# A change to a kernel

A Trainium2 kernel in raw Bass. Each change is traced through the code before it is run; then its result is given, and at the end why.

## The inputs

From the reference program:

~~~python
kernel_name = 'mk_conv_seq_d2_conv_nchw128_r2_251faa'
~~~

The reference program's inputs, by name, type and shape:

~~~text
x: float32 [8, 64, 64, 64]
L0_conv_k_td: float32 [9, 64, 64]
L0_conv_k_dt: float32 [9, 64, 64]
L0_conv_k_lr: float32 [9, 64, 64]
L0_conv_k_rl: float32 [9, 64, 64]
L1_conv_w_fc1: float32 [16, 64]
L1_conv_ln1_w: float32 [16]
L1_conv_ln1_b: float32 [16]
L1_conv_w_fc2: float32 [1600, 16]
L1_conv_ln2_w: float32 [64]
L1_conv_ln2_b: float32 [64]
L1_conv_w_expand: float32 [256, 64]
L1_conv_w_shrink: float32 [64, 256]
L1_conv_grn_gamma: float32 [256]
L1_conv_grn_beta: float32 [256]
~~~

## The kernel

This version passes the check below. Parts that the changes do not touch are left out, as marked.

~~~python
import math
from contextlib import ExitStack
import concourse.bass as bass
from concourse import mybir
F32 = mybir.dt.float32
F32R = mybir.dt.float32r
BF16 = mybir.dt.bfloat16
ALU = mybir.AluOpType
ACT = mybir.ActivationFunctionType
AX = mybir.AxisListType
P = 128
B, C, H, W = 8, 64, 64, 64
TAPS = 9
REACH = 2
OFFSETS = 2 * REACH + 1
WP, HP = W // 2, H // 2
# ... lines 17 to 19 left out
ROWS_A_LOAD = 4
SLOTS = 4
# ... lines 22 to 24 left out
K = 5
KD = 3
CR, CE = C // 4, 4 * C
HALVES = CE // P
EPS = 1e-6
T_GROUP = P // CR
T_GROUPS = -(-K * K // T_GROUP)
UNITS = 2 * B
ROWS = HP // 2
UCOLS = ROWS * W
CROWS = ROWS // 2
COLS = CROWS * W
SUBS = 2
STAT_COLS = UCOLS // 4 // SUBS
XW, XJ = W + K - 1, HP + 2
PE_TAPS = [(1, s) for s in range(K)]
DVE_TAPS = [("cross", 0), ("cross", 1), ("cross", 3), ("cross", 4), ("up", 0), ("up", 4), ("down", 0), ("down", 4),
            ("down", 3), ("cross", 2)]
# ... lines 43 to 48 stand in the diff
        ctx.enter_context(nc.allow_non_contiguous_dma(reason="small parameters and rows of images"))
        psum = ctx.enter_context(nc.psum_tensor("psum", [P, 8, 512], F32))
        bank = [psum[:, i, :] for i in range(8)]
        def sb(name, shape, dt=F32):
            return ctx.enter_context(nc.sbuf_tensor(name, shape, dt))
        kept = dict(
            x=sb("x", [P, B, HP, W]),
            ident=sb("ident", [P, P]),
            ident_half=sb("ident_half", [P, C]),
            centre=sb("centre", [P, 2, C]),
            line_sum=sb("line_sum", [P, B, HP]),
            pick=sb("pick", [P, 32 + SUBS - 1]),
            mean_ce=sb("mean_ce", [P, 1]),
            fc1_t=sb("fc1_t", [P, CR]),
            ln1_wb=sb("ln1_wb", [B, 2, CR]),
            fc2_t=sb("fc2_t", [P, T_GROUPS, P]),
            own_t=sb("own_t", [P, T_GROUP]),
# ... lines 66 to 74 left out
def scans(nc, bank, kept, x, kernels, fc1, ln1_w, ln1_b, fc2, ln2_w, ln2_b,
# ... lines 76 to 80 left out
    with ExitStack() as ctx:
        def sb(name, shape, dt=F32):
            return ctx.enter_context(nc.sbuf_tensor(name, shape, dt))
        def sem(name):
            return ctx.enter_context(nc.semaphore(name))
        by_h = sb("by_h", [P, B, W, HP])
        stage = sb("stage", [P, STAGES, BG, ROWS_A_LOAD, W])
# ... lines 88 to 94 left out
        fc2_in = sb("fc2_in", [P, K * K * CR])
# ... lines 96 to 121 left out
        counts = [H, H - 1, W, W - 1]
        first = [sum(counts[:s]) for s in range(4)]
# ... lines 124 to 147 left out
        def _(sp):
            def load(n):
                for g in range(2):
                    sp.dma_start(
# ... lines 152 to 154 left out
            def load_taps(s):
                k = kernels[s].rearrange("t i o -> i t o")
                for pi in range(2):
                    for po in range(2):
                        lo = pi - po
                        d0 = 1 if lo < 0 else 0
                        n = OFFSETS - abs(lo)
                        t0 = lo + 2 * d0
                        sp.dma_start(taps[C * pi:C * pi + C, s, d0:d0 + n, po, :],
                                     k[:, t0:t0 + 2 * n - 1:2, :]).then_inc(taps_loaded[s], 16)
            load(0)
            sp.wait_ge(taps_zero, 1)
# ... lines 167 to 172 left out
            sp.dma_start(fc1_in[:, 0, :], fc1).then_inc(params, 16)
            sp.dma_start(fc1_in[:, 1, :], fc1).then_inc(params, 16)
            for h in range(2):
                sp.dma_start(fc2_in[C * h:C * h + C, :],
                             fc2.rearrange("(c t) r -> c (t r)", t=K * K)).then_inc(params, 16)
                sp.dma_start(expand_in[:, :, h, :],
                             expand.rearrange("(m o) c -> o m c", m=HALVES)).then_inc(params, 16)
                sp.dma_start(ln2[C * h:C * h + C, 0:1],
                             ln2_w.rearrange("(c a) -> c a", a=1)).then_inc(params, 16)
                sp.dma_start(ln2[C * h:C * h + C, 1:2],
                             ln2_b.rearrange("(c a) -> c a", a=1)).then_inc(params, 16)
            sp.dma_start(shrink_in[:, :], shrink).then_inc(params, 16)
            sp.dma_start(kept["gamma"][:, :], gamma.rearrange("(m o) -> o m", m=HALVES)).then_inc(params, 16)
            sp.dma_start(kept["beta"][:, :], beta.rearrange("(m o) -> o m", m=HALVES)).then_inc(params, 16)
            for i, v in enumerate((ln1_w, ln1_b)):
                sp.dma_start(kept["ln1_wb"][:, i, :],
                             v.rearrange("(a r) -> a r", a=1).to_broadcast([B, CR])).then_inc(params, 16)
            for n in range(STAGES, LOADS):
                sp.wait_ge(x_spread, 4 * (n - STAGES + 1))
                load(n)
        @block.gpsimd
        def _(pool):
# ... lines 195 to 228 left out
            pool.tensor_copy(line_sum, line(3, W - 1)).then_inc(summed, 1)
# ... lines 230 to 232 left out
        def _(act):
            def spread(i, n, part):
                g, p, v = part // 2, part % 2, n % STAGES
                load = STAGES * i + n
                rows = (by_w[:, :, ROWS_A_LOAD * load:ROWS_A_LOAD * (load + 1), :] if isinstance(i, int) else
# ... lines 238 to 240 left out
                act.activation(
                    rows[C * p:C * p + C, BG * g:BG * g + BG, :, :].rearrange("c b h i -> c b (h i)"),
                    stage[C * g:C * g + C, v, :, :, :]
                    .rearrange("c b h (i p) -> c b (h i) p", p=2)[:, :, :, p],
                    ACT.Copy).then_inc(x_spread, 1)
            def turn(r, j, hp, count):
                if count is not None:
                    act.wait_ge(line_done, count)
                for p in range(2):
# ... lines 250 to 254 left out
                    src = (by_w[C * p:C * p + C, :, r, :] if isinstance(r, int) else
                           by_w[C * p:C * p + C, :, bass.ds(r, 1), :].rearrange("c b a i -> c b (a i)"))
                    act.activation(dst, src, ACT.Copy).then_inc(turned, 1)
            def split_taps(s):
                act.wait_ge(taps_loaded[s], 64)
                act.activation(taps_hi[:, s, :, :], taps[:, s, :, :, :].rearrange("p d o c -> p d (o c)"),
                               ACT.Copy).then_inc(later_high, 1)
# ... lines 262 to 284 left out
            act.activation(kept["fc1_t"][:, :], prep_ps[1][:, HALVES * C:HALVES * C + CR], ACT.Copy, scale=1.0 / (H * W))
            act.activation(kept["shrink_t"][:, :, :],
                           prep_ps[1][:, 0:HALVES * C].rearrange("p (m c) -> p m c", m=HALVES), ACT.Copy)
            act.activation(kept["expand_t"][:, :, :],
                           prep_ps[0][:, 0:HALVES * P].rearrange("p (m o) -> p m o", m=HALVES), ACT.Copy)
            n = T_GROUPS - 1
            act.activation(kept["fc2_t"][:, 0:n, :], prep_ps[2][:, 0:n * P].rearrange("k (g c) -> k g c", c=P), ACT.Copy)
            act.activation(kept["fc2_t"][0:CR, n, :], prep_ps[2][0:CR, n * P:(n + 1) * P], ACT.Copy)
            act.wait_ge(line_done, first[3])
            act.activation(kept_line(3, W - 1), line(3, W - 1), ACT.Copy)
        @block.vector
        def _(dve):
            dve.memset(taps[0:C, :, 0, 1, :], 0.0)
            dve.memset(taps[C:P, :, OFFSETS - 1, 0, :], 0.0).then_inc(taps_zero, 1)
            for t in (line_hi, line_lo):
                dve.memset(t[:, 0, :, :].bitcast(F32), 0.0)
                for i0 in (0, REACH + WP):
                    last = dve.memset(t[:, 1:SLOTS, :, i0:i0 + REACH].bitcast(F32), 0.0)
            last.then_inc(line_zero, 1)
# ... lines 304 to 314 left out
            def prepare_constants():
# ... lines 316 to 319 left out
                dve.tensor_tensor(kept["ident_half"][:, :], ident[:, 0:C], ident[:, C:P], ALU.add)
# ... lines 321 to 380 left out
        def _(pe):
# ... lines 382 to 414 left out
            def prepare():
# ... lines 416 to 424 left out
                for g in range(T_GROUPS):
                    n = min(P, K * K * CR - g * P)
# ... lines 427 to 429 left out
            pe.wait_ge(taps_ready, 1)
            scan(0)
            pe.wait_ge(taps_ready, 2)
            scan(1)
            prepare()
            pe.wait_ge(taps_ready, 3)
            pe.wait_ge(line_zero, 2)
            scan(2)
            pe.wait_ge(taps_ready, 4)
            scan(3)
def block_two(nc, psum, kept, out):
    x = kept["x"]
    conv_ps, exp_ps, out_ps, stat_ps = psum[:, 0:4, :], psum[:, 4:6, :], psum[:, 6, :], psum[:, 7, :]
    acc = conv_ps.rearrange("p (u c) (j w) -> p u (c j) w", u=2, w=W)
    with ExitStack() as ctx:
        def sb(name, shape, dt=F32):
# ... lines 446 to 453 stand in the diff
        EXP_SETS = 2
        LAST = UNITS - 1
        FREE_CONV = 4 * (LAST - 2)
        RESP_STEPS = 5
        x_hi = sb("x_hi", [P, 2, ROWS, XW], F32R)
        x_lo = sb("x_lo", [P, 2, ROWS, XW], F32R)
        dyn_hi = sb("dyn_hi", [P, 2, len(PE_TAPS), 2, C], F32R)
        dyn_lo = sb("dyn_lo", [P, 2, len(PE_TAPS), 2, C], F32R)
        crossed = sb("crossed", [P, 2, ROWS, W])
        prod = sb("prod", [P, PART_STEPS, ROWS, W])
        part = sb("part", [P, 2, ROWS, W])
        spread = part[:, 0, :, :].rearrange("p j w -> p (j w)").rearrange("p (g k c) -> p g k c", k=SUBS, c=P)
        last_wide = prod[:, :, :, :].rearrange("p (m h) j w -> p m h (j w)", m=HALVES)
        inner = sb("inner", [P, INNERS, ROWS, W])
        squares = sb("squares", [P, UCOLS])
        mean_sq = sb("mean_sq", [P, STAT_COLS])
# ... lines 470 to 472 left out
        rstd_wide = sb("rstd_wide", [P, UCOLS])
        normed = sb("normed", [P, UCOLS])
        dump = sb("dump", [P, 2 * UCOLS], BF16)
        wide = sb("wide", [P, HALVES, 2, WIDE, UCOLS])
        energy = sb("energy", [P, HALVES, 3])
        resp = sb("resp", [P, 6, HALVES])
        shrink_now = sb("shrink_now", [P, HALVES, C])
        expand_w = sb("expand_w", [P, HALVES, P])
        expand_bias = sb("expand_bias", [P, HALVES])
        out_bias = sb("out_bias", [P, 1])
        eps_col = sb("eps_col", [P, 1])
        pooled = sb("pooled", [P, B])
        hid = sb("hid", [B, 3, CR])
        hid_each = squares[0:B, 0:T_GROUP * CR].rearrange("b (t r) -> b t r", t=T_GROUP)
        hid_stat = sb("hid_stat", [B, 4])
        hid_own = squares[:, 256:256 + T_GROUP * B].rearrange("p (t b) -> p t b", t=T_GROUP)
# ... lines 489 to 494 stand in the diff
        pads = sem("pads")
        weights_mm = sem("weights_mm")
        weights_ready = sem("weights_ready")
        chain = sem("chain")
        pooled_ready = sem("pooled_ready")
        hid_var = sem("hid_var")
        hid_sd = sem("hid_sd")
        hid_ready = sem("hid_ready")
# ... lines 503 to 508 stand in the diff
        dyn_first = sem("dyn_first")
        dyn_ready = sem("dyn_ready")
        crossed_loaded = [sem(f"crossed_loaded{i}") for i in range(2)]
        conv_done = sem("conv_done")
        tap_step = sem("tap_step")
        prod_ready = sem("prod_ready")
        part_step = sem("part_step")
        squared = sem("squared")
        stats_done = sem("stats_done")
        mean_squared = sem("mean_squared")
        var_step = sem("var_step")
        std_ready = sem("std_ready")
        rstd_ready = sem("rstd_ready")
        rstd_stored = [sem(f"rstd_stored{i}") for i in range(2)]
        rstd_spread = sem("rstd_spread")
        spread_made = sem("spread_made")
# ... lines 525 to 536 left out
        SLOTS_RUN = range(-1, UNITS)
        def place(u, kind, col):
            b, h = u // 2, u % 2
            dw = col - 2
            w0, w1 = max(0, -dw), min(W, W - dw)
            j0, j1 = ROWS * h, ROWS * (h + 1)
            if kind == "up":
                lo = max(j0, 1)
                return (x[:, b, lo - 1:j1 - 1, w0 + dw:w1 + dw], slice(lo - j0, ROWS), slice(w0, w1),
                        tap_all[:, col, b:b + 1])
            if kind == "down":
                hi = min(j1, HP - 1)
                return (x[:, b, j0 + 1:hi + 1, w0 + dw:w1 + dw], slice(0, hi - j0), slice(w0, w1),
                        tap_all[:, (K - 1) * K + col, b:b + 1])
            return crossed[:, h, :, w0 + dw:w1 + dw], slice(0, ROWS), slice(w0, w1), tap_cross[:, col, b:b + 1]
# ... lines 552 to 555 left out
            if k < 2 * (LAST - 3):
                return out_ps
            return psum[:, (6, 7, 2, 6, 4, 5, 0, 1)[k - 2 * (LAST - 3)], :]
        gamma_ps = stat_ps[:, 2 * STAT_COLS + 4:2 * STAT_COLS + 4 + HALVES]
        factor_ps = stat_ps[:, 2 * STAT_COLS + 8:2 * STAT_COLS + 8 + HALVES]
        def grown(u):
            return wide[:, :, :, u % WIDE, :] if u < LAST else last_wide
        last_shrink = var[:, :].rearrange("p (m c) -> p m c", m=HALVES)
        late_normed = crossed[:, 0, :, :].rearrange("p j w -> p (j w)")
        def normed_of(u):
            return normed[:, :] if u < LAST - 1 else late_normed if u == LAST - 1 else squares[:, :]
        def resp_col(b):
            return stat_ps[:, 2 * STAT_COLS:2 * STAT_COLS + 1] if b < B - 1 else psum[:, 3, 0:1]
        block = ctx.enter_context(nc.Block())
        @block.sync
        def _(sp):
            o = out.rearrange("b c (j p) w -> b p c j w", p=2)
# ... lines 573 to 579 stand in the diff
                sp.dma_start(crossed[C:P, h, 0:hi - ROWS * h - 1, :],
                             x[0:C, b, ROWS * h + 1:hi, :]).then_inc(crossed_loaded[h], 16)
            def store(u):
                b, j = u // 2, ROWS * (u % 2)
                sp.wait_ge(finished, 2 * (u + 1))
                for p in range(2):
                    sp.dma_start(o[b, p][:, j:j + ROWS, :], x[C * p:C * p + C, b, j:j + ROWS, :]).then_inc(stored, 16)
            def store_chunk(u, c):
                b, j = u // 2, ROWS * (u % 2) + CROWS * c
                sp.wait_ge(finished, 2 * u + c + 1)
                for p in range(2):
                    sp.dma_start(o[b, p][:, j:j + CROWS, :], x[C * p:C * p + C, b, j:j + CROWS, :]).then_inc(stored, 16)
            def spread_rstd(u):
                sp.wait_ge(rstd_ready, u + 1)
                if u > 1:
                    sp.wait_ge(rstd_spread, 32 * (u - 1))
                sp.dma_start(rstd_dram[u % 2], rstd[:, u % 2, :]).then_inc(rstd_stored[u % 2], 16)
                sp.wait_ge(rstd_stored[u % 2], 16 * (u // 2 + 1))
                if u > 0:
                    sp.wait_ge(normed_ready, u)
                rows = rstd_dram[u % 2].rearrange("(g q) n -> g (q n)", g=4)
                for h in range(2):
                    mine = rows[:, SUBS * h * STAT_COLS:SUBS * (h + 1) * STAT_COLS].rearrange("(a g) n -> a g n", a=1)
                    sp.dma_start(rstd_wide[C * h:C * h + C, :].rearrange("p (g n) -> p g n", g=4),
                                 mine.to_broadcast([C, 4, SUBS * STAT_COLS])).then_inc(rstd_spread, 16)
            cross(0)
            for s in SLOTS_RUN:
                if s - 1 in range(UNITS):
# ... lines 608 to 610 left out
                if s + 2 < UNITS:
                    cross(s + 2)
            for u in range(LAST - 4, LAST - 1):
                store(u)
            for u in range(LAST - 1, UNITS):
                for c in range(2):
                    store_chunk(u, c)
            sp.wait_ge(stored, 32 * (UNITS + 2))
        @block.gpsimd
        def _(pool):
            for t in (x_hi, x_lo):
                for w in (0, W + 2):
                    pool.memset(t[:, :, :, w:w + 2].bitcast(F32), 0.0)
            pool.memset(eps_col[:, :], EPS).then_inc(pads, 1)
            def split_high(u):
                pool.wait_ge(conv_done, 2 * (u - 1))
                pool.tensor_copy(x_hi[:, u % 2, :, 2:2 + W],
                                 x[:, u // 2, ROWS * (u % 2):ROWS * (u % 2 + 1), :]).then_inc(xhi_ready, 1)
            def split_low(u):
                pool.wait_ge(xhi_ready, u + 1)
                pool.tensor_tensor(x_lo[:, u % 2, :, 2:2 + W], x[:, u // 2, ROWS * (u % 2):ROWS * (u % 2 + 1), :],
                                   x_hi[:, u % 2, :, 2:2 + W].bitcast(F32), ALU.subtract).then_inc(xlo_ready, 1)
            def add_part(u, rows, cols, other):
# ... lines 634 to 643 stand in the diff
                diagonal = kept["ident_half"][:, :].rearrange("p (a c) -> p a c", a=1).to_broadcast(shape)
                if b >= 2:
                    pool.wait_ge(conv_done, 4 * (b - 1))
                for t, full in ((tap_hi, dyn_hi), (tap_lo, dyn_lo)):
                    t = t[:, b, :, :].bitcast(F32).rearrange("p t (o a) -> p (t o) a", a=1).to_broadcast(shape)
                    last = pool.tensor_tensor(full[:, b % 2, :, :, :].rearrange("p t o c -> p (t o) c"),
                                              diagonal, t, ALU.mult)
                last.then_inc(dyn_ready, 1)
            def norm(u):
                pool.wait_ge(rstd_spread, 32 * (u + 1))
                if 0 < u < LAST - 1:
                    pool.wait_ge(exp_done, 4 * u)
                image = inner[:, u % INNERS, :, :].rearrange("p j w -> p (j w)")
                pool.tensor_tensor(normed_of(u), image, rstd_wide[:, :], ALU.mult).then_inc(normed_ready, 1)
# ... lines 658 to 664 stand in the diff
                                     row.to_broadcast([P, 4, 2, C])).then_inc(spread_made, 1)
            for s in range(UNITS):
# ... lines 667 to 673 stand in the diff
                    split_low(s + 2)
                if s % 2 == 0 and s // 2 + 1 < B:
                    make_dyn(s // 2 + 1)
            make_spread()
            norm(LAST - 1)
        @block.scalar
        def _(act):
            def split_high(u):
# ... lines 682 to 699 stand in the diff
                               ACT.Square).then_inc(squared, 1)
            def square_mean(u):
                act.wait_ge(stats_done, u + 1)
                act.activation(mean_sq[:, :], stat_ps[:, 0:STAT_COLS], ACT.Square).then_inc(mean_squared, 1)
            def root(u):
                act.wait_ge(var_step, VAR_STEPS * (u + 1))
                if u > 0:
                    act.wait_ge(rstd_ready, u)
                act.activation(std[:, :], var[:, :], ACT.Sqrt, bias=eps_col[:, :]).then_inc(std_ready, 1)
            def root_energy(b):
                act.wait_ge(energy_summed, b + 1)
                if b > 0:
                    act.wait_ge(resp_step, RESP_STEPS * b)
                act.activation(resp[:, 1, :], resp[:, 0, :], ACT.Sqrt).then_inc(resp_root, 1)
            def gelu(u, m, c):
                act.wait_ge(exp_done, 4 * u + 2 * m + c + 1)
                if m == 0 and WIDE <= u < LAST:
                    act.wait_ge(out_done, 2 * (u - WIDE) + c + 1)
# ... lines 718 to 732 left out
            act.activation(hid_stat[:, 2:3], hid_stat[:, 1:2], ACT.Sqrt, bias=eps_col[0:B, :],
                           scale=1.0 / CR).then_inc(hid_sd, 1)
            split_high(0)
            split_high(1)
            act.wait_ge(weights_mm, 1)
            act.activation(expand_w[:, :, :], exp_ps[:, 0, 0:HALVES * P].rearrange("p (m o) -> p m o", m=HALVES), ACT.Copy)
            act.activation(expand_bias[:, :], exp_ps[:, 1, 0:HALVES], ACT.Copy)
            act.activation(out_bias[:, :], exp_ps[:, 1, HALVES:HALVES + 1], ACT.Copy).then_inc(weights_ready, 1)
            act.wait_ge(taps_known, 1)
            for s in SLOTS_RUN:
                w, e, n = s - 1, s - 2, s - 3
                if n in range(UNITS):
                    add_squares(n, 1)
                if w in range(UNITS):
                    square(w)
                if s + 1 < UNITS:
                    product(s + 1, 0)
                if w in range(UNITS):
                    square_mean(w)
# ... lines 752 to 764 stand in the diff
            square_mean(LAST)
            root_energy(B - 2)
            root(LAST)
            for i in range(4):
                gelu(LAST - 1, i // 2, i % 2)
                if i == 1:
                    add_squares(LAST - 1, 0)
            for i in range(4):
                gelu(LAST, i // 2, i % 2)
            root_energy(B - 1)
        @block.vector
        def _(dve):
            n_chain = [0]
            def link(ins):
                n_chain[0] += 1
                ins.then_inc(chain, 1)
                dve.wait_ge(chain, n_chain[0])
            def split_low(u):
                dve.wait_ge(xhi_ready, u + 1)
                dve.tensor_tensor(x_lo[:, u, :, 2:2 + W], x[:, 0, ROWS * u:ROWS * (u + 1), :],
                                  x_hi[:, u, :, 2:2 + W].bitcast(F32), ALU.subtract).then_inc(xlo_first, 1)
            def make_dyn():
                shape = [P, 2 * len(PE_TAPS), C]
                diagonal = kept["ident_half"][:, :].rearrange("p (a c) -> p a c", a=1).to_broadcast(shape)
                for t, full, ready in ((tap_hi, dyn_hi, dyn_first), (tap_lo, dyn_lo, dyn_ready)):
                    t = t[:, 0, :, :].bitcast(F32).rearrange("p t (o a) -> p (t o) a", a=1).to_broadcast(shape)
# ... lines 791 to 811 stand in the diff
                dve.scalar_tensor_tensor(out=here, in0=src, scalar=weight, in1=here, op0=ALU.mult,
                                         op1=ALU.add).then_inc(tap_step, 1)
            def second_chunk():
                dve.wait_ge(crossed_loaded[0], 32)
                src, rows, cols, weight = place(0, *DVE_TAPS[-1])
# ... lines 817 to 832 stand in the diff
                link(dve.scalar_tensor_tensor(out=second, in0=second, scalar=1.0, in1=acc[:, 0, CROWS:ROWS, :],
                                              op0=ALU.mult, op1=ALU.add))
                dve.scalar_tensor_tensor(out=inner[:, 0, 0:CROWS, :], in0=part[:, 0, 0:CROWS, :], scalar=1.0,
                                         in1=acc[:, 0, 0:CROWS, :], op0=ALU.mult, op1=ALU.add).then_inc(tap_step, 1)
            def make_var(u):
                dve.wait_ge(mean_squared, u + 1)
                if u > 0:
                    dve.wait_ge(std_ready, u)
                squares_mean = stat_ps[:, STAT_COLS:2 * STAT_COLS]
                dve.tensor_tensor(var[:, :], squares_mean, mean_sq[:, :], ALU.subtract).then_inc(var_step, 1)
                dve.wait_ge(var_step, VAR_STEPS * u + 1)
                dve.scalar_tensor_tensor(out=var[:, :], in0=var[:, :], scalar=0.0, in1=squares_mean, op0=ALU.max,
                                         op1=ALU.min).then_inc(var_step, 1)
            def make_rstd(u):
                dve.wait_ge(std_ready, u + 1)
                if u > 1:
                    dve.wait_ge(rstd_stored[u % 2], 16 * (u // 2))
                dve.reciprocal(rstd[:, u % 2, :], std[:, :]).then_inc(rstd_ready, 1)
            def norm(c):
                dve.wait_ge(wide_done, c + 1)
                dve.tensor_tensor(squares[:, c * COLS:(c + 1) * COLS],
                                  inner[:, LAST % INNERS, c * CROWS:(c + 1) * CROWS, :].rearrange("p j w -> p (j w)"),
# ... lines 855 to 877 left out
                dve.wait_ge(resp_step, n + 2)
                gamma, factor = (gamma_ps, factor_ps) if b < B - 1 else (kept["gamma"][:, :], resp[:, 5, :])
                dve.scalar_tensor_tensor(out=resp[:, 4, :], in0=resp[:, 1, :], scalar=resp[:, 3, 0:1],
                                         in1=gamma, op0=ALU.mult, op1=ALU.mult).then_inc(resp_step, 1)
                dve.wait_ge(resp_step, n + 3)
                dve.tensor_scalar(factor, resp[:, 4, :], 1.0, None, ALU.add).then_inc(resp_step, 1)
                dve.wait_ge(resp_step, n + 4)
                shape = [P, HALVES, C]
                dve.tensor_tensor(shrink_now[:, :, :] if b < B - 1 else last_shrink, kept["shrink_t"][:, :, :],
                                  factor.rearrange("p (m a) -> p m a", a=1).to_broadcast(shape),
                                  ALU.mult).then_inc(resp_step, 1)
            def finish(u, c):
                k = 2 * u + c
                b, j = u // 2, ROWS * (u % 2) + CROWS * c
                dve.wait_ge(out_done, k + 1)
                here = x[:, b, j:j + CROWS, :].rearrange("p j w -> p (j w)")
# ... lines 894 to 899 stand in the diff
            link(dve.memset(crossed[C:P, 1, ROWS - 1, :], 0.0))
            dve.wait_ge(pool_mm, 1)
            link(dve.tensor_reduce(hid_stat[:, 0:1], out_ps[0:B, 0:CR], AX.X, ALU.add))
            link(dve.tensor_scalar(hid_stat[:, 0:1], hid_stat[:, 0:1], 1.0 / CR, None, ALU.mult))
            link(dve.tensor_scalar(hid[:, 0, :], out_ps[0:B, 0:CR], hid_stat[:, 0:1], None, ALU.subtract))
            dve.tensor_tensor_reduce(hid[:, 1, :], hid[:, 0, :], hid[:, 0, :], 1.0, 0.0, ALU.mult, ALU.add,
                                     hid_stat[:, 1:2]).then_inc(hid_var, 1)
            dve.wait_ge(hid_sd, 1)
            link(dve.reciprocal(hid_stat[:, 3:4], hid_stat[:, 2:3]))
            link(dve.scalar_tensor_tensor(out=hid[:, 2, :], in0=hid[:, 0, :], scalar=hid_stat[:, 3:4],
                                          in1=kept["ln1_wb"][:, 0, :], op0=ALU.mult, op1=ALU.mult))
            shape = [B, T_GROUP, CR]
            dve.tensor_tensor(hid_each[:, :, :], hid[:, 2:3, :].to_broadcast(shape),
                              kept["ln1_wb"][:, 1:2, :].to_broadcast(shape), ALU.add).then_inc(hid_ready, 1)
            dve.wait_ge(pool_mm, 2)
            shape = [P, T_GROUP, B]
# ... lines 916 to 922 left out
            link(dve.tensor_copy(tap_all[:, :, :].rearrange("p t b -> p (t b)"), stat_ps[:, 0:K * K * B]))
            for pi in range(2):
                half = slice(C * pi, C * pi + C)
                for po in range(2):
                    row = pi - po + 2
                    last = dve.tensor_copy(tap[half, :, :, po].rearrange("p b s -> p s b"),
                                           tap_all[half, row * K:(row + 1) * K, :])
            link(last)
            link(dve.tensor_copy(tap_hi[:, :, :, :], tap[:, :, :, :]))
            link(dve.tensor_tensor(tap_lo[:, :, :, :], tap[:, :, :, :], tap_hi[:, :, :, :].bitcast(F32), ALU.subtract))
            make_dyn()
            dve.tensor_copy(tap_cross[0:C, :, :], tap_all[0:C, K:2 * K, :])
            link(dve.tensor_copy(tap_cross[C:P, :, :], tap_all[C:P, 3 * K:4 * K, :]))
            dve.sem_inc(taps_known, 1)
            second_chunk()
            for s in SLOTS_RUN:
                w, n, v = s - 1, s - 3, s - 5
# ... lines 940 to 946 stand in the diff
                if v >= 0:
                    finish(v, 0)
                take(2)
                if n in range(UNITS) and n % 2 == 1:
                    sum_energy(n // 2)
                if w in range(UNITS):
                    make_var(w)
                take(1)
                if w in range(UNITS):
                    make_rstd(w)
                take(1)
                if v >= 0:
                    finish(v, 1)
# ... lines 960 to 966 stand in the diff
            make_var(LAST)
            make_rstd(LAST)
            finish(LAST - 4, 1)
            respond(B - 2)
            norm(0)
            norm(1)
            add_squares(LAST - 1, 1)
            finish(LAST - 3, 0)
            add_squares(LAST, 0)
            add_squares_chunk(0)
            add_squares_chunk(1)
            sum_energy(B - 1)
            respond(B - 1)
            finish(LAST - 3, 1)
            for u in (LAST - 2, LAST - 1, LAST):
                for c in range(2):
                    finish(u, c)
        @block.tensor
        def _(pe):
# ... lines 986 to 996 left out
                                       kept["beta"][:, m:m + 1], start=(m == 0), stop=(m == HALVES - 1))
                mm.then_inc(weights_mm, 1)
            pe.wait_ge(hid_ready, 1)
            pe.matmul(out_ps[:, 2 * CR:2 * CR + B],
                      hid_each[:, :, :].rearrange("b t r -> b (t r)"),
                      kept["ident"][0:B, 0:B], start=True, stop=True).then_inc(pool_mm, 1)
            pe.wait_ge(own_ready, 1)
            for g in range(T_GROUPS):
                n = min(T_GROUP, K * K - T_GROUP * g)
                mm = pe.matmul(stat_ps[:, g * T_GROUP * B:(g * T_GROUP + n) * B], kept["fc2_t"][0:n * CR, g, :],
                               hid_own[0:n * CR, 0:n, :].rearrange("k t b -> k (t b)"), start=True, stop=True)
            mm.then_inc(pool_mm, 1)
            fold_weights()
            PIECES = 3
            def convolve(u, piece):
                b = u // 2
# ... lines 1013 to 1019 stand in the diff
                        pe.wait_ge(xlo_first, u + 1)
                    if u == 0:
                        pe.wait_ge(dyn_first, 1)
                    elif u % 2 == 0:
                        pe.wait_ge(dyn_ready, b + 1)
                products = [(n, part) for n in range(len(PE_TAPS)) for part in range(3)]
                per = len(products) // PIECES
                for n, part in products[per * piece:per * (piece + 1)]:
                    _, col = PE_TAPS[n]
                    if (u, c, n, part) == (0, 0, 0, 2):
                        pe.wait_ge(dyn_ready, 1)
                    weight, image = ((dyn_hi, x_hi), (dyn_hi, x_lo), (dyn_lo, x_hi))[part]
# ... lines 1032 to 1037 stand in the diff
                pe.wait_ge(squared, u + 1)
                if u > 0:
                    pe.wait_ge(var_step, VAR_STEPS * u)
                flat = inner[:, u % INNERS, :, :].rearrange("p j w -> p (j w)")
                for n, image in enumerate((flat, squares)):
                    for k in range(SUBS):
                        for g in range(4):
                            at = (g * SUBS + k) * STAT_COLS
                            mm = pe.matmul(stat_ps[32 * g:32 * g + 32, n * STAT_COLS:(n + 1) * STAT_COLS],
                                           kept["pick"][:, SUBS - 1 - k:SUBS - 1 - k + 32],
                                           image[:, at:at + STAT_COLS], start=(k == 0), stop=(k == SUBS - 1))
                mm.then_inc(stats_done, 1)
            def widen(c):
# ... lines 1051 to 1057 stand in the diff
                        mm = pe.matmul(psum[:, 2 + c, at:at + STAT_COLS], spread[:, 2 * c + g, k, :], rstd[:, LAST % 2, :],
                                       start=True, stop=True)
                mm.then_inc(wide_done, 1)
            def expand(u, m, c):
                e = 4 * u + 2 * m + c
                if e == 0:
                    pe.wait_ge(weights_ready, 1)
# ... lines 1065 to 1071 stand in the diff
                    pe.wait_ge(gelu_done, e - EXP_SETS + 1)
                for hp in range(2):
                    half = slice(C * hp, C * hp + C)
                    mm = pe.matmul(exp_set(e)[:, hp, :], expand_w[half, m, :], normed_of(u)[half, c * COLS:(c + 1) * COLS],
                                   start=True, stop=True)
                mm.then_inc(exp_done, 1)
            def respond(b):
                pe.wait_ge(resp_root, b + 1)
                if b == B - 2:
                    pe.wait_ge(var_step, VAR_STEPS * UNITS)
                if b > 0:
                    pe.wait_ge(resp_step, RESP_STEPS * b)
                for m in range(HALVES):
                    mm = pe.matmul(resp_col(b), kept["mean_ce"][:, :].to_broadcast([P, P]), resp[:, 1, m:m + 1],
                                   start=(m == 0), stop=(m == HALVES - 1))
                mm.then_inc(resp_mean, 1)
            def shrink(u, c):
# ... lines 1089 to 1102 left out
            for s in SLOTS_RUN:
                u, w, e, n, v = s + 1, s - 1, s - 2, s - 3, s - 5
                def conv(piece):
                    if u < UNITS:
                        convolve(u, piece)
                def at_e(m, c):
                    if e in range(UNITS):
# ... lines 1110 to 1116 left out
                if w in range(UNITS):
# ... lines 1118 to 1123 left out
                if n in range(UNITS) and n % 2 == 1:
# ... lines 1125 to 1171 left out
~~~

## The check

Each version is built for the chip and then run in the instruction-level simulator with its race detector on. The run must end, and the outputs must be finite and agree with the reference within bounds. A version can fail by a data race, a semaphore race, a deadlock, NaN or inf, wrong values, a read of memory that it has not written, or a refusal by the build. The simulator fills memory that was never written with NaN and refuses most reads of bytes that still belong to an earlier tile. The race detector takes semaphore waits and drains, with what follows from them, as order. Queue order serves between TensorE's matmuls and transposes, except in the row-tile case below; on another engine it does not order a compute instruction's write after an earlier compute instruction's read, whatever the distance. It also counts as data races, when nothing orders them, two engines on one PSUM bank and 32-partition quadrant, reads included; two matmuls from different row tiles of one tiling mode into one bank and quadrant; and two Pool instructions in which different Q7 cores both read or both write the same 16 partitions, the cores being counted from each operand's start partition. A wait on an engine's compute instruction covers its earlier compute instructions. Most reads of SBUF or PSUM bytes last written under another tensor's name are refused, padding included.

## Change 1, to the kernel above

~~~diff
--- before.py
+++ after.py
@@ -43,6 +43,17 @@
 MIDDLE = [("down", 2), ("up", 2)]
 SIDES = [("up", 1), ("down", 1), ("up", 3)]
 ACT_TAPS = [MIDDLE + SIDES, MIDDLE[::-1] + SIDES]
+EXTRA, EXTRA_COL = (2, 3, 4), 3
+def dve_taps(u):
+    return [t for t in DVE_TAPS if u not in EXTRA or t not in (("cross", EXTRA_COL), ("down", EXTRA_COL))]
+def act_taps(u):
+    return [t for t in ACT_TAPS[u % 2] if u not in EXTRA or t != ("up", EXTRA_COL)]
+def taps_end(u):
+    return sum(len(dve_taps(i)) + 1 for i in range(u + 1))
+def prods_end(u):
+    return sum(len(act_taps(i)) for i in range(u + 1))
+def parts_end(u):
+    return sum(len(act_taps(i)) - 1 for i in range(u + 1))
 def build(nc, x, k_td, k_dt, k_lr, k_rl, fc1, ln1_w, ln1_b, fc2, ln2_w, ln2_b,
           expand, shrink, gamma, beta, out):
     with ExitStack() as ctx:
@@ -446,8 +457,7 @@
             return ctx.enter_context(nc.sbuf_tensor(name, shape, dt))
         def sem(name):
             return ctx.enter_context(nc.semaphore(name))
-        N_DVE, N_ACT = len(DVE_TAPS) + 1, len(ACT_TAPS[0])
-        PART_STEPS = N_ACT - 1
+        PART_STEPS = len(ACT_TAPS[0]) - 1
         VAR_STEPS = 2
         WIDE = 3
         INNERS = 2
@@ -489,6 +499,8 @@
         tap_all = sb("tap_all", [P, K * K, B])
         tap_cross = sb("tap_cross", [P, K, B])
         tap = sb("tap", [P, B, len(PE_TAPS), 2])
+        tap_far = sb("tap_far", [P, 2, 2, 2])
+        far = wide[:, 0, 0, WIDE - 1, 0:4 * P].rearrange("p (b t o c) -> p b t o c", b=2, t=2, o=2)
         tap_hi = sb("tap_hi", [P, B, len(PE_TAPS), 2], F32R)
         tap_lo = sb("tap_lo", [P, B, len(PE_TAPS), 2], F32R)
         rstd_dram = nc.dram_tensor("rstd_dram", [2, P, STAT_COLS], F32, kind="Internal").ap()
@@ -503,6 +515,8 @@
         own_ready = sem("own_ready")
         pool_mm = sem("pool_mm")
         taps_known = sem("taps_known")
+        far_taps = sem("far_taps")
+        far_ready = sem("far_ready")
         xhi_ready = sem("xhi_ready")
         xlo_first = sem("xlo_first")
         xlo_ready = sem("xlo_ready")
@@ -573,7 +587,7 @@
             def cross(u):
                 b, h = u // 2, u % 2
                 if u >= 2:
-                    sp.wait_ge(tap_step, N_DVE * (u - 1))
+                    sp.wait_ge(tap_step, taps_end(u - 2))
                 lo, hi = max(ROWS * h - 1, 0), min(ROWS * (h + 1) + 1, HP)
                 sp.dma_start(crossed[0:C, h, ROWS - (ROWS * (h + 1) - 1 - lo):ROWS, :],
                              x[C:P, b, lo:ROWS * (h + 1) - 1, :]).then_inc(crossed_loaded[h], 16)
@@ -634,10 +648,10 @@
                 dst = part[:, u % 2, rows, cols]
                 pool.tensor_tensor(dst, dst, other, ALU.add).then_inc(part_step, 1)
             def add_product(u, n):
-                _, rows, cols, _ = place(u, *ACT_TAPS[u % 2][n])
-                pool.wait_ge(prod_ready, N_ACT * u + n + 1)
+                _, rows, cols, _ = place(u, *act_taps(u)[n])
+                pool.wait_ge(prod_ready, prods_end(u - 1) + n + 1)
                 if u + n > 1:
-                    pool.wait_ge(part_step, PART_STEPS * u + n - 1)
+                    pool.wait_ge(part_step, parts_end(u - 1) + n - 1)
                 add_part(u, rows, cols, prod[:, n - 1, rows, cols])
             def make_dyn(b):
                 shape = [P, 2 * len(PE_TAPS), C]
@@ -658,7 +672,7 @@
             pool.wait_ge(taps_known, 1)
             pool.wait_ge(dyn_ready, 1)
             def make_spread():
-                pool.wait_ge(tap_step, N_DVE * LAST)
+                pool.wait_ge(tap_step, taps_end(LAST - 1))
                 for k in range(SUBS):
                     row = kept["ident"][:, :].rearrange("p (g h k a) -> p g h k a", g=4, k=SUBS, a=1)[:, :, 0:2, k, :]
                     pool.tensor_copy(spread[:, :, k, :].rearrange("p g (h c) -> p g h c", c=C),
@@ -667,7 +681,7 @@
                 e = s - 2
                 if e >= 0:
                     norm(e)
-                for n in range(1, N_ACT):
+                for n in range(1, len(act_taps(s))):
                     add_product(s, n)
                 if s + 2 < UNITS:
                     split_high(s + 2)
@@ -682,18 +696,32 @@
                 act.activation(x_hi[:, u % 2, :, 2:2 + W], x[:, u // 2, ROWS * (u % 2):ROWS * (u % 2 + 1), :],
                                ACT.Copy).then_inc(xhi_ready, 1)
             def product(u, n):
-                src, rows, cols, weight = place(u, *ACT_TAPS[u % 2][n])
+                src, rows, cols, weight = place(u, *act_taps(u)[n])
                 if n == 0:
                     if u > 1:
-                        act.wait_ge(tap_step, N_DVE * (u - 1))
+                        act.wait_ge(tap_step, taps_end(u - 2))
                     dst = part[:, u % 2, rows, cols]
                 else:
                     if u >= 1:
-                        act.wait_ge(part_step, PART_STEPS * (u - 1) + n)
+                        act.wait_ge(part_step, parts_end(u - 2) + min(n, len(act_taps(u - 1)) - 1))
                     dst = prod[:, n - 1, rows, cols]
                 act.activation(dst, src, ACT.Copy, scale=weight).then_inc(prod_ready, 1)
+            def make_far():
+                copies = [(pi, po, t, row) for pi in range(2) for po in range(2)
+                          for t, row in enumerate((pi - po, pi - po + 4)) if row in range(K)]
+                act.wait_ge(far_taps, 1)
+                for pi, po, t, row in copies:
+                    act.activation(tap_far[C * pi:C * pi + C, :, t, po],
+                                   tap_all[C * pi:C * pi + C, row * K + EXTRA_COL, 1:3], ACT.Copy).then_inc(far_taps, 1)
+                act.wait_ge(far_taps, len(copies) + 1)
+                for b in range(2):
+                    for t in range(2):
+                        for o in range(2):
+                            last = act.activation(far[:, b, t, o, :], kept["ident_half"][:, :], ACT.Copy,
+                                                  scale=tap_far[:, b, t, o:o + 1])
+                last.then_inc(far_ready, 1)
             def square(u):
-                act.wait_ge(tap_step, N_DVE * (u + 1))
+                act.wait_ge(tap_step, taps_end(u))
                 if u > 0:
                     act.wait_ge(stats_done, u)
                 act.activation(squares[:, :], inner[:, u % INNERS, :, :].rearrange("p j w -> p (j w)"),
@@ -752,13 +780,15 @@
                     root(w)
                 if n in range(UNITS) and n % 2 == 1:
                     root_energy(n // 2)
+                if s == 0:
+                    make_far()
                 for i, between in enumerate(((1, 2), (), (3, 4), ())):
                     if e in range(UNITS):
                         gelu(e, i // 2, i % 2)
                     if i == 1 and e in range(UNITS):
                         add_squares(e, 0)
                     for p in between:
-                        if s + 1 < UNITS:
+                        if s + 1 < UNITS and p < len(act_taps(s + 1)):
                             product(s + 1, p)
             square(LAST)
             act.activation(hid_stat[:, 0:1], eps_col[0:B, :], ACT.Sqrt)
@@ -791,21 +821,21 @@
                     dve.tensor_tensor(full[:, 0, :, :, :].rearrange("p t o c -> p (t o) c"),
                                       diagonal, t, ALU.mult).then_inc(ready, 1)
             def add_part(u):
-                dve.wait_ge(part_step, PART_STEPS * (u + 1))
-                dve.wait_ge(tap_step, N_DVE * u + N_DVE - 1)
+                dve.wait_ge(part_step, parts_end(u))
+                dve.wait_ge(tap_step, taps_end(u) - 1)
                 if u >= INNERS:
                     dve.wait_ge(normed_ready, u - INNERS + 1)
                 dve.scalar_tensor_tensor(out=inner[:, u % INNERS, :, :], in0=part[:, u % 2, :, :], scalar=1.0,
                                          in1=acc[:, u % 2, :, :], op0=ALU.mult, op1=ALU.add).then_inc(tap_step, 1)
             def take_tap(u, i):
-                if i == N_DVE - 1:
+                if i == len(dve_taps(u)):
                     return add_part(u) if u > 0 else add_first_part()
-                src, rows, cols, weight = place(u, *DVE_TAPS[i])
+                src, rows, cols, weight = place(u, *dve_taps(u)[i])
                 if i == 0:
                     dve.wait_ge(conv_done, 1 if u == 0 else 2 * (u + 1))
                     dve.wait_ge(crossed_loaded[u % 2], 32 * (u // 2 + 1))
                 else:
-                    dve.wait_ge(tap_step, N_DVE * u + i)
+                    dve.wait_ge(tap_step, taps_end(u - 1) + i)
                 if u == 0:
                     src, rows = src[:, 0:CROWS - rows.start, :], slice(rows.start, CROWS)
                 here = acc[:, u % 2, rows, cols]
@@ -817,16 +847,16 @@
                 first_acc = out_ps.rearrange("p (j w) -> p j w", w=W)
                 link(dve.tensor_scalar(first_acc[:, 0:rows.stop - CROWS, cols], src[:, CROWS - rows.start:rows.stop - rows.start, :],
                                        weight, None, ALU.mult))
-                for i in range(N_DVE - 2):
+                for i in range(len(DVE_TAPS) - 1):
                     src, rows, cols, weight = place(0, *DVE_TAPS[i])
                     here = first_acc[:, 0:rows.stop - CROWS, cols]
                     ins = dve.scalar_tensor_tensor(out=here, in0=src[:, CROWS - rows.start:rows.stop - rows.start, :],
                                                    scalar=weight, in1=here, op0=ALU.mult, op1=ALU.add)
                     link(ins)
             def add_first_part():
-                dve.wait_ge(part_step, PART_STEPS)
+                dve.wait_ge(part_step, parts_end(0))
                 dve.wait_ge(conv_done, 2)
-                dve.wait_ge(tap_step, N_DVE - 1)
+                dve.wait_ge(tap_step, taps_end(0) - 1)
                 second = inner[:, 0, CROWS:ROWS, :]
                 link(dve.scalar_tensor_tensor(out=second, in0=part[:, 0, CROWS:ROWS, :], scalar=1.0,
                                               in1=out_ps.rearrange("p (j w) -> p j w", w=W), op0=ALU.mult, op1=ALU.add))
@@ -894,6 +924,7 @@
                 dve.scalar_tensor_tensor(out=here, in0=out_bank(k), scalar=out_bias[:, :], in1=here,
                                          op0=ALU.add, op1=ALU.add).then_inc(finished, 1)
             dve.memset(energy[:, :, 2:3], 0.0)
+            dve.memset(tap_far[:, :, :, :], 0.0).then_inc(far_taps, 1)
             dve.tensor_reduce(pooled[:, :], kept["line_sum"][:, :, :], AX.X, ALU.add).then_inc(pooled_ready, 1)
             dve.memset(crossed[0:C, 0, 0, :], 0.0)
             dve.tensor_copy(gamma_ps, kept["gamma"][:, :])
@@ -940,7 +971,7 @@
                 taken = [0]
                 def take(n):
                     if s in range(UNITS):
-                        for i in range(taken[0], min(taken[0] + n, N_DVE)):
+                        for i in range(taken[0], min(taken[0] + n, len(dve_taps(s)) + 1)):
                             take_tap(s, i)
                     taken[0] += n
                 take(2)
@@ -960,7 +991,7 @@
                 take(1)
                 if n in range(UNITS) and n % 2 == 1:
                     respond(n // 2)
-                take(N_DVE)
+                take(len(DVE_TAPS) + 1)
             finish(LAST - 4, 0)
             add_squares(LAST - 2, 1)
             sum_energy(B - 2)
@@ -1013,7 +1044,7 @@
                 c, piece = divmod(piece, PIECES)
                 if piece == 0 and c == 0:
                     if u >= 2:
-                        pe.wait_ge(tap_step, N_DVE * (u - 1))
+                        pe.wait_ge(tap_step, taps_end(u - 2))
                         pe.wait_ge(xlo_ready, u - 1)
                     else:
                         pe.wait_ge(pads, 1)
@@ -1032,6 +1063,16 @@
                     mm = pe.matmul(conv_ps[:, 2 * (u % 2) + c, :], weight[:, b % 2, n, :, :].rearrange("p o c -> p (o c)"),
                                    image[:, u % 2, CROWS * c:CROWS * (c + 1), col:col + W],
                                    start=((n, part) == products[0]), stop=((n, part) == products[-1]))
+                if piece == 1 and u in EXTRA:
+                    if u == EXTRA[0]:
+                        pe.wait_ge(far_ready, 1)
+                    h, dw = u % 2, EXTRA_COL - 2
+                    here = conv_ps[:, 2 * (u % 2) + c, :].rearrange("p (j w) -> p j w", w=W)
+                    for t, dj in enumerate((-1, 1)):
+                        j0 = ROWS * h + CROWS * c
+                        lo, hi = max(j0, -dj), min(j0 + CROWS, HP - dj)
+                        pe.matmul(here[:, lo - j0:hi - j0, 0:W - dw], far[:, b - 1, t, :, :].rearrange("p o c -> p (o c)"),
+                                  x[:, b, lo + dj:hi + dj, dw:W], start=False, stop=False)
                 if piece == PIECES - 1:
                     mm.then_inc(conv_done, 1)
             def statistics(u):
@@ -1051,7 +1092,7 @@
                 if c == 0:
                     pe.wait_ge(rstd_ready, UNITS)
                     pe.wait_ge(spread_made, SUBS)
-                    pe.wait_ge(tap_step, N_DVE * UNITS)
+                    pe.wait_ge(tap_step, taps_end(LAST))
                 for g in range(2):
                     for k in range(SUBS):
                         at = (g * SUBS + k) * STAT_COLS
@@ -1065,7 +1106,7 @@
                 if m == 0 and (c == 0 or u == LAST):
                     pe.wait_ge(normed_ready, u + 1 + c)
                 if e == FREE_CONV + 1:
-                    pe.wait_ge(tap_step, N_DVE * LAST)
+                    pe.wait_ge(tap_step, taps_end(LAST - 1))
                 if 0 < e <= FREE_CONV:
                     pe.wait_ge(gelu_done, e)
                 elif e >= FREE_CONV + EXP_SETS:
~~~

### Trace

1. Hunks in order.
- Constants: `EXTRA = (2, 3, 4)`, `EXTRA_COL = 3`, filtered lists `dve_taps`, `act_taps`, running totals `taps_end`, `prods_end`, `parts_end`.
- `PART_STEPS` stays 4; `N_DVE` and `N_ACT` vanish.
- New `tap_far` [P,2,2,2]; `far`, a view of `wide` slot 2; semaphores `far_taps`, `far_ready`.
- SP `cross`, Pool `add_product`, `make_spread` and the Pool loop bound: new counts.
- ACT `product`, `square`: new counts; new `make_far` at s == 0; `product` guarded by list length.
- DVE `add_part`, `take_tap`, `second_chunk`, `add_first_part`, `take`: new counts; a memset of `tap_far`.
- PE `convolve`: fp32 matmuls in piece 1 of units 2 to 4; `widen` and `expand`: new counts.

2. Which taps leave, and does the PE supply them? DVE loses ("cross",3) and ("down",3); ACT loses ("up",3). A tap of source parity pi, output parity po and row shift dj has kernel row pi - po + 2*dj + 2. For dj = -1 this is pi - po; for dj = +1 it is pi - po + 4, exactly `enumerate((pi - po, pi - po + 4))`. Equal parities give rows 0 and 4 (up, down); (1,0) gives row 1 at t=0, and (0,1) gives row 3 at t=1, matching `tap_cross` rows K:2K and 3K:4K. The three removed taps are all there, each once.

3. Copies into `tap_far`: (0,0) two, (0,1) one, (1,0) one, (1,1) two, so six. `far_taps` goes 1 by the DVE memset, then 7; ACT waits 1 and then `len(copies) + 1` = 7. ACT's own increments follow its wait for 1, so only the memset can meet that. Entries without a row keep the memset's zero. Source and destination are both [64,2]; `1:3` picks b = 1 and 2, and the matmul's `far[:, b - 1]` gives 0 for units 2 and 3, and 1 for unit 4.

4. Is `tap_all` ready for ACT? ACT passes `act.wait_ge(taps_known, 1)` before the slot loop; the DVE linked the copy into `tap_all` before `sem_inc(taps_known, 1)`. Ordered. The scale operand `tap_far[:, b, t, o:o+1]` is [P,1], and the wait for 7 covers the same-engine write before read.

5. `far`: 4*P = 512 of UCOLS = 1024; (b t o c) = 2*2*2*64 = 512. Eight activations fill all of it before `far_ready`. Is it intact until the last read? Reads are by convolve(2), (3), (4), at PE slots s = 1, 2, 3. The first other writer of slot 2 in the printed lines is gelu(2), at s = 4, which waits `exp_done` at 9 or more. That count is reached by expand(2,0,0), issued at PE slot 4 behind convolve(4). A wait on that instruction covers the earlier PE work, so the overwrite is ordered after the reads. The name is `wide` throughout, and gelu(0), gelu(1) use slots 0 and 1.

6. Matmul shape: `here[:, ..., 0:63]`, moving `x[..., 1:64]`, rows equal, at most 8*63 = 504 columns. Unit 2, c=0: j0=0; dj=-1 gives lo=1, hi=8, source rows 0 to 6; dj=+1 gives 0 to 8, source 1 to 8. Unit 3, c=1: j0=24; dj=+1 gives hi = min(32,31) = 31, source 25 to 31. Unit 4 repeats unit 2 in image 2. No row leaves the image, and columns agree with `place` for dw=1. The weight is [128,128]: row (pi,c), column (po,c). Both operands are F32 in SBUF, and the output is one PSUM bank.

7. Accumulation: products are 15, five per piece. The start flag is at product 0 in piece 0, over the full bank; the stop is in piece 2. The extra matmuls sit in piece 1 with both flags false, so the written bits are set and they add, as the Trainium skill's PSUM page describes. `mm` is reassigned in piece 2 before `conv_done`, whose wait in `take_tap` (2*(u+1)) covers the extras. Mixing fp32 and fp32r in a group is not ruled out by anything the Trainium skill says; each adds fp32 results.

8. Does anything write `x` while the PE reads it? The printed writer is `finish(v)`, v = s - 5, so units 2 to 5 are written from slot 7 on, behind `out_done`, which comes from PE work after convolve(4). Unit 3's read of unit 2's row 15, and unit 2's read of row 16, fall well before. `x` itself comes from the earlier block, and `split_high(0)` reads it with no wait either; the lines that close that block are partly left out.

9. Tap counts. `taps_end`: 11, 22, 31, 40, 49, 60, and so on. Unit 2: 8 taps plus one add = 9. `take` calls add 2, then left-out calls, then `take(11)`, clipped at 9. take_tap(2,i) waits 22 + i; add_part waits 30 and brings 31. convolve(4), cross(4) and product(4,0) wait 31, the end of unit 2: right for bank, `crossed` and `part`. take_tap(15,0) does not wait on `tap_step`; its add brings taps_end(15) = 170, as 16*11 - 6, the value `widen` awaits. The loop in `second_chunk` runs 9 taps as before (11 - 2), and `add_first_part` waits 10.

10. Product counts: `prods_end` 5, 10, 14, 18, 22, 27; `parts_end` 4, 8, 11, 14, 17, 21. ACT for unit 2 gives n = 0 then 1, 2, 3; p = 4 is skipped. Pool runs n = 1..3, waiting 10 + n + 1. Unit 5, n = 4 writes `prod[3]`, last read by unit 1; it waits parts_end(3) + min(4,3) = 17, unit 4's end, which covers it. Unit 2, n=4 does not exist. Unit 1, n waits 0 + n, as before. The first product of each unit (`MIDDLE`) still defines all of `part`.

11. Could `far_ready` close a cycle? The PE waits in slot 1. ACT reaches make_far after product(0,*), needing no semaphore, and product(1,0), needing none; in slot 0 w, e, n are negative. The `tap_far` memset is near the head of the DVE stream. No cycle.

12. Space, bytes per partition. Kept, printed: 65536 + 512 + 256 + 512 + 1024 + 132 + 4 + 64 + 128 + 2048 + 32 = 70248; `shrink_t`, `expand_t`, gamma, beta by use about 1552, giving 71800. Block two: x_hi/lo 17408, dyn 10240, crossed 8192, prod 16384, part 8192, inner 8192, squares 4096, mean_sq 512, var/std/rstd about 2048, rstd_wide, normed and dump 12288, wide 49152, small tensors to expand_w 1608, bias columns 16, pooled/hid/hid_stat 240, tap tensors 1920: 140488. Sum 212288, plus 32 = 212320 against about 212,800. Rounding small tensors to 32 bytes adds about 224. It fits, though lines 66 to 74 and 470 to 472 are unseen.

13. Weighing: the arithmetic, counts and orders agree. The riskiest new access is `far` inside `wide` slot 2, closed by `act.wait_ge(exp_done, 4 * u + 2 * m + c + 1)` against PE queue order. What remains is tight space and left-out lines. The forecast is that the version passes.

Verdict before the run: it passes the check (chance of passing: 86 in 100).

### Result

The version passed the check.

## Why change 1 passed

A near version failed with a data race:

~~~text
RaceCondition: Serialization hazard (Pool instruction with Q7 core 0 reading SBUF partitions 64-79 then Pool instruction with Q7 core 4 reading SBUF partitions 64-79): the earlier instruction is Pool instruction #344 and engine Pool is only synchronized with Pool instructions through #336 when the current instruction issues; two Q7 cores both reading, or both writing, the same 16 SBUF partitions at the same time can corrupt data and hang the Pool engine (seen on trn2 hardware). Make the Pool engine wait for the earlier instruction's completion before it issues the current one.
Earlier instruction:
[cut]
~~~

From that version to this one:

~~~diff
--- before.py
+++ after.py
@@ -672,13 +672,4 @@
             pool.wait_ge(taps_known, 1)
             pool.wait_ge(dyn_ready, 1)
-            pool.memset(tap_far[0:C, :, 0, 1], 0.0)
-            pool.memset(tap_far[C:P, :, 1, 0], 0.0)
-            for pi in range(2):
-                for po in range(2):
-                    for t, row in enumerate((pi - po, pi - po + 4)):
-                        if row in range(K):
-                            last = pool.tensor_copy(tap_far[C * pi:C * pi + C, :, t, po],
-                                                    tap_all[C * pi:C * pi + C, row * K + EXTRA_COL, 1:3])
-            last.then_inc(far_taps, 1)
             def make_spread():
                 pool.wait_ge(tap_step, taps_end(LAST - 1))
@@ -717,5 +708,11 @@
                 act.activation(dst, src, ACT.Copy, scale=weight).then_inc(prod_ready, 1)
             def make_far():
+                copies = [(pi, po, t, row) for pi in range(2) for po in range(2)
+                          for t, row in enumerate((pi - po, pi - po + 4)) if row in range(K)]
                 act.wait_ge(far_taps, 1)
+                for pi, po, t, row in copies:
+                    act.activation(tap_far[C * pi:C * pi + C, :, t, po],
+                                   tap_all[C * pi:C * pi + C, row * K + EXTRA_COL, 1:3], ACT.Copy).then_inc(far_taps, 1)
+                act.wait_ge(far_taps, len(copies) + 1)
                 for b in range(2):
                     for t in range(2):
@@ -928,4 +925,5 @@
                                          op0=ALU.add, op1=ALU.add).then_inc(finished, 1)
             dve.memset(energy[:, :, 2:3], 0.0)
+            dve.memset(tap_far[:, :, :, :], 0.0).then_inc(far_taps, 1)
             dve.tensor_reduce(pooled[:, :], kept["line_sum"][:, :, :], AX.X, ALU.add).then_inc(pooled_ready, 1)
             dve.memset(crossed[0:C, 0, 0, :], 0.0)
~~~

The change adds six half-width copies into `tap_far`, on partitions 0 to 63 or 64 to 127. The engine that runs them decides the case. The near version ran them on Pool, as `pool.tensor_copy(tap_far[C * pi:C * pi + C, :, t, po], ...)`. By the message and the settled rule, Q7 cores are counted from the operand's start partition. A copy starting at 64 is therefore read by core 0 on partitions 64-79, while a following full-width Pool instruction reads them with core 4.

Two memsets and six copies make eight instructions, which fits the gap from #336 to #344, so #344 is likely the last copy. The message's second instruction is likely `add_product(0, 1)`. Its wait on `prod_ready` follows ACT, not that copy's completion, and `far_taps` was awaited by ACT only.

Here Pool has none of this work. `dve.memset(tap_far[:, :, :, :], 0.0).then_inc(far_taps, 1)` clears the buffer. ACT makes the copies after `taps_known`, and `act.wait_ge(far_taps, len(copies) + 1)` waits for 7 before the scale operands are read. `far` lies in `wide` slot 2. Its first printed overwrite, gelu(2), waits for `exp_done` 9, from an expansion queued behind convolve(4).

On a chip. No chip run of this version is shown, and a pass in the simulator leaves that open.

The trace in hindsight. The forecast was right. Steps 3 and 4 decided it: 1 + 6 increments give 7, and ACT passes `taps_known` before reading `tap_all`. Step 5 closed the reuse of `wide`. The Q7 hazard of the near version was not discussed, but no such Pool copy remains here.

Step 9 is false in "then left-out calls": every `take` call is printed, namely 2, 2, 1, 1, 1 and then 11. Seven items precede the last call, and the final two of a nine-item unit fall to it. The other recounted numbers hold.

The pass settles for the simulator and build the space doubt of step 12, which rested on left-out lines, the fp32 and fp32r mix of step 7, and the unseen closing of the earlier block's writes to `x` in step 8.

To carry over. When small half-width copies are added to Pool, count the Q7 cores from each operand's start partition and look for a wait on their completion before the next full-width Pool instruction. When they move to another engine, recheck the handshake from the clearing memset through the copies to the scale reads.
